# FFN attention: probability transposes moved from TensorE to the DMA crossbar as scaled fp16 halves, with the SP queue's early loads and output stores re-ordered around them

A Trainium2 kernel in raw Bass, reviewed for correctness before it was run.

## The reference

~~~python
import numpy as np
import jax
import jax.numpy as jnp
def _softmax(x, axis=-1):
    return jax.nn.softmax(x, axis=axis)
def _gelu(x):
    return jax.nn.gelu(x, approximate=True)
def _silu(x):
    return jax.nn.silu(x)
def _sigmoid(x):
    return jax.nn.sigmoid(x)
def _layernorm(x, axis=-1, eps=1e-05):
    m = jnp.mean(x, axis=axis, keepdims=True)
    v = jnp.var(x, axis=axis, keepdims=True)
    return (x - m) / jnp.sqrt(v + eps)
def _scatter_add(tgt, idx, src, axis=0):
    return tgt.at[idx].add(src)
def _segment_sum(src, seg, n):
    return jax.ops.segment_sum(src, seg, n)
kernel_name = 'mk_macaron_d1_jaxref_r8_08ded8'
def setup_inputs(seed: int=0):
    np.random.seed(seed)
    _w = jnp.asarray
    def _L0_attn_setup():
        import jax, jax.numpy as jnp
        import numpy as np
        B, SQ, HIDDEN = (2, 256, 256)
        HEADS, GROUPS, KVC = (16, 4, 128)
        HPG = HEADS // GROUPS
        LAYER_INDEX = 1
        SCALE = KVC ** (-0.5)
        key = jax.random.key(seed)
        k1, k2, k3, k4 = jax.random.split(key, 4)
        return {'x': jax.random.normal(k1, (B, SQ, HIDDEN), jnp.float32), 'w_q': jax.random.normal(k2, (HIDDEN, HEADS * KVC), jnp.float32) * 0.02, 'w_kv': jax.random.normal(k3, (HIDDEN, 2 * GROUPS * KVC), jnp.float32) * 0.02, 'w_dense': jax.random.normal(k4, (HEADS * KVC, HIDDEN), jnp.float32) * 0.02}
    _L0_attn_in = _L0_attn_setup()
    def _L0_ffn_setup():
        import jax, jax.numpy as jnp
        import numpy as np
        MIN_EXPERTS = 2
        NEG_INF = -1000000000.0
        def _l2norm(x, axis):
            return x / jnp.maximum(jnp.linalg.norm(x, axis=axis, keepdims=True), 1e-12)
        def _ste(x):
            return x + jax.lax.stop_gradient((x > 0).astype(x.dtype) - x)
        def _forward(hidden_states, sim_matrix, gates, q_proj, k_proj, v_proj, o_proj):
            B, T, C = hidden_states.shape
            E = gates.shape[0]
            H = q_proj.shape[-1]
            x = hidden_states.reshape(B * T, C)
            logits = _l2norm(x, -1) @ _l2norm(sim_matrix, 0) - jax.nn.sigmoid(gates)
            gated = jax.nn.relu(logits)
            mask = _ste(gated)
            inactive = jnp.sum(mask, axis=1) == 0
            fb_idx = jax.lax.top_k(logits, MIN_EXPERTS)[1]
            fb_mask = jnp.max(jax.nn.one_hot(fb_idx, E, dtype=mask.dtype), axis=1)
            mask = jnp.where(inactive[:, None] & (fb_mask > 0), jnp.ones_like(mask), mask)
            masked_logits = jnp.where(mask > 0, gated, jnp.full_like(gated, NEG_INF))
            probs = jax.nn.softmax(masked_logits, axis=-1)
            w = probs * (mask > 0)
            def mix(proj):
                pe = jnp.einsum('nc,ech->neh', x, proj)
                return jnp.einsum('ne,neh->nh', w, pe).reshape(B, T, H)
            q, k, v = (mix(q_proj), mix(k_proj), mix(v_proj))
            scale = 1.0 / jnp.sqrt(jnp.asarray(H, dtype=q.dtype))
            scores = jnp.einsum('bqh,bkh->bqk', q, k) * scale
            causal = jnp.tril(jnp.ones((T, T), dtype=bool))
            scores = jnp.where(causal[None], scores, jnp.full_like(scores, NEG_INF))
            attn = jax.nn.softmax(scores, axis=-1)
            ao = jnp.einsum('bqk,bkh->bqh', attn, v).reshape(B * T, H)
            wa = jnp.einsum('ne,nh->enh', w, ao)
            out = jnp.einsum('enh,ehc->nc', wa, o_proj)
            return out.reshape(B, T, C)
        key = jax.random.key(seed)
        ks = jax.random.split(key, 6)
        B, T, C, H, E = (4, 256, 256, 128, 16)
        xavier_qkv = float(np.sqrt(2.0 / (C + H)))
        return {'hidden_states': jax.random.normal(ks[0], (B, T, C), dtype=jnp.float32), 'sim_matrix': jax.random.normal(ks[1], (C, E), dtype=jnp.float32), 'gates': jnp.full((E,), -6.0, dtype=jnp.float32), 'q_proj': jax.random.normal(ks[2], (E, C, H), dtype=jnp.float32) * xavier_qkv, 'k_proj': jax.random.normal(ks[3], (E, C, H), dtype=jnp.float32) * xavier_qkv, 'v_proj': jax.random.normal(ks[4], (E, C, H), dtype=jnp.float32) * xavier_qkv, 'o_proj': jax.random.normal(ks[5], (E, H, C), dtype=jnp.float32) * xavier_qkv}
    _L0_ffn_in = _L0_ffn_setup()
    _d = {'L0_attn_x': _L0_attn_in['x'], 'L0_attn_w_q': _L0_attn_in['w_q'], 'L0_attn_w_kv': _L0_attn_in['w_kv'], 'L0_attn_w_dense': _L0_attn_in['w_dense'], 'L0_ffn_sim_matrix': _L0_ffn_in['sim_matrix'], 'L0_ffn_gates': _L0_ffn_in['gates'], 'L0_ffn_q_proj': _L0_ffn_in['q_proj'], 'L0_ffn_k_proj': _L0_ffn_in['k_proj'], 'L0_ffn_v_proj': _L0_ffn_in['v_proj'], 'L0_ffn_o_proj': _L0_ffn_in['o_proj']}
    _x0 = _d['L0_attn_x']
    _d['L0_attn_x'] = jax.random.normal(jax.random.fold_in(jax.random.key(seed), 1), (8, 512, 256), dtype=_x0.dtype)
    del _x0
    return _d
def reference(L0_attn_x, L0_attn_w_q, L0_attn_w_kv, L0_attn_w_dense, L0_ffn_sim_matrix, L0_ffn_gates, L0_ffn_q_proj, L0_ffn_k_proj, L0_ffn_v_proj, L0_ffn_o_proj):
    def _L0_attn_ref(x, w_q, w_kv, w_dense):
        import jax, jax.numpy as jnp
        import numpy as np
        B, SQ, HIDDEN = (2, 256, 256)
        HEADS, GROUPS, KVC = (16, 4, 128)
        HPG = HEADS // GROUPS
        LAYER_INDEX = 1
        SCALE = KVC ** (-0.5)
        b, sq, _ = x.shape
        sk = sq
        q = jnp.einsum('bsh,he->bse', x, w_q).reshape(b, sq, GROUPS, HPG, KVC)
        kv = jnp.einsum('bsh,he->bse', x, w_kv)
        k, v = jnp.split(kv, 2, axis=-1)
        k = k.reshape(b, sk, GROUPS, KVC)
        v = v.reshape(b, sk, GROUPS, KVC)
        scores = jnp.einsum('bqgpd,bkgd->bgqpk', q, k) * (SCALE / LAYER_INDEX)
        scores = scores.astype(jnp.float32) * LAYER_INDEX
        causal = jnp.arange(sq)[:, None] >= jnp.arange(sk)[None, :]
        scores = jnp.where(causal[None, None, :, None, :], scores, -jnp.inf)
        probs = jax.nn.softmax(scores, axis=-1).astype(x.dtype)
        ctx = jnp.einsum('bgqpk,bkgd->bqgpd', probs, v).reshape(b, sq, HEADS * KVC)
        return jnp.einsum('bse,eh->bsh', ctx, w_dense)
    def _L0_ffn_ref(hidden_states, sim_matrix, gates, q_proj, k_proj, v_proj, o_proj):
        import jax, jax.numpy as jnp
        import numpy as np
        MIN_EXPERTS = 2
        NEG_INF = -1000000000.0
        def _l2norm(x, axis):
            return x / jnp.maximum(jnp.linalg.norm(x, axis=axis, keepdims=True), 1e-12)
        def _ste(x):
            return x + jax.lax.stop_gradient((x > 0).astype(x.dtype) - x)
        def _forward(hidden_states, sim_matrix, gates, q_proj, k_proj, v_proj, o_proj):
            B, T, C = hidden_states.shape
            E = gates.shape[0]
            H = q_proj.shape[-1]
            x = hidden_states.reshape(B * T, C)
            logits = _l2norm(x, -1) @ _l2norm(sim_matrix, 0) - jax.nn.sigmoid(gates)
            gated = jax.nn.relu(logits)
            mask = _ste(gated)
            inactive = jnp.sum(mask, axis=1) == 0
            fb_idx = jax.lax.top_k(logits, MIN_EXPERTS)[1]
            fb_mask = jnp.max(jax.nn.one_hot(fb_idx, E, dtype=mask.dtype), axis=1)
            mask = jnp.where(inactive[:, None] & (fb_mask > 0), jnp.ones_like(mask), mask)
            masked_logits = jnp.where(mask > 0, gated, jnp.full_like(gated, NEG_INF))
            probs = jax.nn.softmax(masked_logits, axis=-1)
            w = probs * (mask > 0)
            def mix(proj):
                pe = jnp.einsum('nc,ech->neh', x, proj)
                return jnp.einsum('ne,neh->nh', w, pe).reshape(B, T, H)
            q, k, v = (mix(q_proj), mix(k_proj), mix(v_proj))
            scale = 1.0 / jnp.sqrt(jnp.asarray(H, dtype=q.dtype))
            scores = jnp.einsum('bqh,bkh->bqk', q, k) * scale
            causal = jnp.tril(jnp.ones((T, T), dtype=bool))
            scores = jnp.where(causal[None], scores, jnp.full_like(scores, NEG_INF))
            attn = jax.nn.softmax(scores, axis=-1)
            ao = jnp.einsum('bqk,bkh->bqh', attn, v).reshape(B * T, H)
            wa = jnp.einsum('ne,nh->enh', w, ao)
            out = jnp.einsum('enh,ehc->nc', wa, o_proj)
            return out.reshape(B, T, C)
        return _forward(hidden_states, sim_matrix, gates, q_proj, k_proj, v_proj, o_proj)
    x = L0_attn_x
    x = x + 0.5 * _L0_ffn_ref(_layernorm(x, axis=-1), L0_ffn_sim_matrix, L0_ffn_gates, L0_ffn_q_proj, L0_ffn_k_proj, L0_ffn_v_proj, L0_ffn_o_proj)
    x = x + _L0_attn_ref(_layernorm(x, axis=-1), L0_attn_w_q, L0_attn_w_kv, L0_attn_w_dense)
    x = x + 0.5 * _L0_ffn_ref(_layernorm(x, axis=-1), L0_ffn_sim_matrix, L0_ffn_gates, L0_ffn_q_proj, L0_ffn_k_proj, L0_ffn_v_proj, L0_ffn_o_proj)
    return x
_drawn_inputs = setup_inputs
def setup_inputs(seed=0):
    import zlib
    import numpy as np
    out = dict(_drawn_inputs(seed))
    spreads = {'L0_ffn_gates': (-6.0, 0.6)}
    factors = {'L0_attn_w_q': 8.0,
     'L0_ffn_sim_matrix': 3.716,
     'L0_ffn_q_proj': 8.0,
     'L0_ffn_k_proj': 8.0,
     'L0_ffn_v_proj': 3.191,
     'L0_ffn_o_proj': 3.233}
    for name, (base, spread) in spreads.items():
        noise = np.random.default_rng([zlib.crc32(name.encode()), seed]).standard_normal(out[name].shape)
        drawn = base * np.exp(spread * noise) if base else spread * noise
        out[name] = jnp.asarray(drawn.astype(out[name].dtype))
    for name, factor in factors.items():
        out[name] = (out[name] * factor).astype(out[name].dtype)
    return out
~~~

## The kernel before

This version passed the check below.

Parts that the change does not touch are left out, as marked.

~~~python
import math
from contextlib import ExitStack
import concourse.bass as bass
from concourse import mybir
ALU = mybir.AluOpType
ACT = mybir.ActivationFunctionType
AX = mybir.AxisListType
F32 = mybir.dt.float32
F32R = mybir.dt.float32r
BF16 = mybir.dt.bfloat16
F16 = mybir.dt.float16
P = 128
B, SEQ, C = 8, 512, 256
CK = C // P
QT = SEQ // P
TILES = B * QT
E, H = 16, 128
HEADS, GROUPS, D = 16, 4, 128
PER = HEADS // GROUPS
LN_EPS = 1e-5
NORM_MIN = 1e-12
SCALE = float(H) ** -0.5
MASKED = -1e30
BIGGEST = 3e38
QKV = 3 * H
OG = E // 2
WIDE = QKV + 2 * E
RING = 4
STAGE_MIX, MIX_IN_FLIGHT = 10, 4
STAGE_OUT, OUT_IN_FLIGHT = 4, 2
AHEAD = 3
LATE_OUT = 7
EARLY_LO = (14, 15)
ON_POOL = (5, 7, 13)
class Resident:
    pass
def reach(eng, sem, value):
    if not isinstance(value, int) or value > 0:
        eng.wait_ge(sem, value)
def settle(eng):
    eng.nop(nofuse=True)
def tile_of(x, T):
    if isinstance(T, int):
        return x[:, T, :]
# ... lines 45 to 47 left out
HL = 2
K_COLS = GROUPS * D
Q_COLS = 1024
EARLY = 8
LATE = 4
class AttentionWeights:
    def __init__(self, nc, ctx, w_q, w_kv, w_dense):
# ... lines 55 to 62 left out
        self.loaded = [ctx.enter_context(nc.semaphore(f"aw_loaded{i}")) for i in range(EARLY)]
        self.hi = ctx.enter_context(nc.semaphore("aw_hi"))
        self.lo = ctx.enter_context(nc.semaphore("aw_lo"))
        self.lo_pool = ctx.enter_context(nc.semaphore("aw_lo_pool"))
# ... lines 67 to 71 left out
    def place(self, nc, at, small):
# ... lines 73 to 79 left out
        for name, shape in self.shapes().items():
# ... lines 81 to 84 left out
            self.end[name] = at
    def parts(self, n, dst=None, stage=None):
        _, name, k, col, width = self.pieces[n]
        dst = self.early[name] if dst is None else dst
        stage = self.raw[n] if n < EARLY else stage[:, (n - EARLY) % (LATE - 1)]
        return stage[:, 0:width], dst[:, 0, k, col:col + width], dst[:, 1, k, col:col + width]
    def wait_loaded(self, eng, n):
        eng.wait_ge(self.loaded[n % EARLY], 16 * (n // EARLY + 1))
    def split_hi(self, act, n, dst=None, stage=None):
        raw, hi, _ = self.parts(n, dst, stage)
        self.wait_loaded(act, n)
        act.activation(hi, raw, ACT.Copy).then_inc(self.hi, 1)
    def split_lo(self, dve, n):
        raw, hi, lo = self.parts(n)
        dve.wait_ge(self.hi, n + 1)
        dve.tensor_tensor(lo, raw, as_f32(hi), ALU.subtract).then_inc(self.lo, 1)
    def split_lo_pool(self, pool, n, dst=None, stage=None):
        raw, hi, lo = self.parts(n, dst, stage)
        pool.wait_ge(self.hi, n + 1)
        pool.tensor_tensor(lo, raw, as_f32(hi), ALU.subtract).then_inc(self.lo_pool, 1)
class Constants:
    def __init__(self, nc, ctx, m):
        def sb(n, shape):
            return ctx.enter_context(nc.sbuf_tensor(n, shape, F32))
        def sem(n):
            return ctx.enter_context(nc.semaphore(n))
# ... lines 111 to 122 left out
    def load(self, sp, sim_matrix, gates):
        sp.dma_start(self.sim[:], sim_matrix.rearrange("(k p) e -> p k e", p=P)).then_inc(self.loaded, 16)
        sp.dma_start(self.gate[:], gates.partition_broadcast(P)).then_inc(self.loaded, 16)
    def fill(self, pool, ones):
        m, filled = self.m, self.filled
# ... lines 128 to 135 left out
        pool.affine_select(out=m.causal[:, SEQ - P:], in_=m.causal[:, SEQ - P:], compare_op=ALU.is_ge, fill=MASKED, base=0,
                           pattern=[[-1, P]], channel_multiplier=1).then_inc(filled, 1)
        pool.tensor_scalar(m.rank[:], m.rank_i[:], 1.0 / 64, None, ALU.mult).then_inc(filled, 1)
        pool.wait_ge(filled, 8)
    def inverse_norm(self, pool):
        pool.wait_ge(self.copied, 1)
        pool.tensor_scalar(self.norm[:], self.norm[:], NORM_MIN ** 2, None, ALU.max).then_inc(self.clamped, 1)
        pool.wait_ge(self.clamped, 1)
        pool.tensor_tensor(self.rnorm[:], self.norm[:], self.m.power[:, 0:E], ALU.pow).then_inc(self.powered, 1)
# ... lines 145 to 150 left out
    def squares(self, dve):
        dve.wait_ge(self.loaded, 32)
        dve.tensor_tensor(self.sq[:], self.sim[:], self.sim[:], ALU.mult).then_inc(self.squared, 1)
    def sigmoids(self, dve):
        dve.wait_ge(self.gexp, 1)
        dve.tensor_scalar(self.gate[:], self.gate[:], 1.0, None, ALU.add).then_inc(self.gsum, 1)
        dve.wait_ge(self.gsum, 1)
        dve.reciprocal(self.m.sig[:], self.gate[:]).then_inc(self.gsum, 1)
# ... lines 159 to 173 left out
    def gate_exps(self, act):
        act.wait_ge(self.loaded, 32)
        act.activation(self.gate[:], self.gate[:], ACT.Exp, scale=-1.0).then_inc(self.gexp, 1)
    def split_hi(self, act):
        act.wait_ge(self.unit, 1)
        for k in range(CK):
            act.activation(self.m.simw[:, k, 0:E], self.simn[:, k], ACT.Copy).then_inc(self.hi, 1)
def ffn_slots(eng, slot):
    for T in range(TILES + 2):
        slot(T, T % QT)
def inside(T, lag):
    return not isinstance(T, int) or 0 <= T - lag < TILES
def mix_bank(T, e):
    return (e if not inside(T, 2) else e + e // 2) % RING
def out_bank(T, g):
    return (g if not inside(T, 0) else 3 * g + 2) % RING
def lo_of(n):
    if n in ON_POOL:
        return "pool", ON_POOL.index(n) + 1
    return "dve", n + 1 - sum(i < n for i in ON_POOL)
def ffn(nc, m, name, aw, sim_matrix, gates, q_proj, k_proj, v_proj, o_proj, x_in, out):
    with ExitStack() as ctx:
        def sb(n, shape, dt=F32):
            return ctx.enter_context(nc.sbuf_tensor(f"{name}_{n}", shape, dt))
        def ps(n):
            return ctx.enter_context(nc.psum_tensor(f"{name}_{n}", [P, 512], F32))
        def sem(n):
            return ctx.enter_context(nc.semaphore(f"{name}_{n}"))
        def mix_half(e, half):
# ... lines 203 to 205 left out
            return wm[:, at:at + CK * QKV].rearrange("p (k n) -> p k n", k=CK)
        def gate_columns(columns):
            return wm[:, 0:CK * WIDE].rearrange("p (k n) -> p k n", k=CK)[:, :, columns]
        at = nc.sbuf_base
        wm = sb("mix_weights", [P, CK * WIDE + (2 * E - 1) * CK * QKV], F32R)
        wo = sb("out_weights", [P, OG, 2, 2 * C], F32R)
        stage_mix = nc.alloc_sbuf_tensor_at(f"{name}_mix_stage", [P, STAGE_MIX, CK * QKV], F32,
                                            offset=nc.sbuf_base - 4 * OG * 2 * 2 * C)
        stage_out = sb("out_stage", [P, STAGE_OUT, 2 * C])
        stats = sb("ln_stats", [P, 2, 6])
        mv = sb("ln_mean_var", [P, 2, 2])
        var_eps = sb("ln_var_eps", [P, 1])
        rstd = sb("ln_rstd", [P, 2])
        y = sb("y", [P, 2, C])
        y_sq = sb("y_squares", [P, C])
        y_ss = sb("y_sum_squares", [P, 2])
        y_ss_min = sb("y_ss_clamped", [P, 1])
        y_rn = sb("y_rnorm", [P, 2])
        yT = sb("yT", [P, 2, 2, C], F32R)
# ... lines 225 to 242 left out
        g_rsum = sb("gate_rsum", [P, 1])
        w = sb("w", [P, QT, E])
        w_out = sb("w_out", [P, 2, E])
        acc = sb("mix_sums", [P, 2, 2, QKV])
        qkv = sb("qkv", [P, QKV])
        qT = sb("qT", [P, 2, P], F32R)
        kT = sb("kT", [P, QT, 2, P], F32R)
        v = sb("v", [P, QT, 2, H], F32R)
        s_bias = sb("score_bias", [P, 1])
        prob = sb("prob", [P, SEQ])
        p_sum = sb("prob_sum", [P, 1])
        p_rsum = sb("prob_rsum", [P, 1])
        pT = sb("probT", [P, QT, 2, P], F32R)
        av_half = sb("av_half", [P, P])
        av = sb("av", [P, P])
        avT = sb("avT", [P, 2, 2, P], F32R)
        odd = sb("out_odd", [P, 2, C])
        ring = [ps(f"ring{i}") for i in range(RING)]
        head = ps("first_expert")
        tr = ps("transposes")
        sc = ps("scores")
        pt = ps("probs_av")
# ... lines 265 to 274 left out
        yT_tr, yT_hi, yT_lo = sem("yT_tr"), sem("yT_hi"), sem("yT_lo")
        sim_in, head_ready, dot_read, logit_done, top_done = sem("sim_in"), sem("head_rdy"), sem("dot_read"), sem("logit"), sem("top")
        pool_gate, key_top_done, g_exp_done = sem("pool_gate"), sem("key_top"), sem("g_exp")
        kept_done, rsum_done, w_done, w_out_done = sem("kept"), sem("g_rsum"), sem("w"), sem("w_out")
        mix_ready, mix_done, out_ready, out_done = sem("mix_rdy"), sem("mix_done"), sem("out_rdy"), sem("out_done")
        merged, v_hi, v_lo = sem("merged"), sem("v_hi"), sem("v_lo")
        qk_tr, qk_hi, qk_lo = sem("qk_tr"), sem("qk_hi"), sem("qk_lo")
        scores_ready, sbias_done, exp_done = sem("scores_rdy"), sem("sbias"), sem("exp")
        p_rsum_done = sem("p_rsum")
        pt_tr, pt_hi, pt_lo, av_ready = sem("pt_tr"), sem("pt_hi"), sem("pt_lo"), sem("av_rdy")
        av_half_done, av_done, av_hi, av_lo = sem("av_half"), sem("av"), sem("av_hi"), sem("av_lo")
        x_merged = sem("x_merged")
        if out is not None:
            stored = sem("stored")
        NORMED = TILES + QT if aw else TILES
        block = ctx.enter_context(nc.Block())
        def staged(eng, n):
            if n < E:
                rounds = nth * E // MIX_IN_FLIGHT + n // MIX_IN_FLIGHT + 1
# ... lines 294 to 297 left out
        def hi_done(eng, n):
            eng.wait_ge(w_hi, nth * (E + OG) + n + 1)
        def split_done(eng, n):
            where, count = lo_of(n)
            if where == "pool":
                eng.wait_ge(w_lo_pool, nth * len(ON_POOL) + count)
            else:
                eng.wait_ge(w_lo, nth * (E + OG - len(ON_POOL)) + count)
        def last_tile_past(eng, size):
            eng.wait_ge(mix_ready, (E - 1) * (TILES - 1) + -(-size // (8 * CK * QKV)) - 1)
        def early_split_hi(act, n):
            last_tile_past(act, aw.end[aw.pieces[n][1]] - at)
# ... lines 310 to 322 left out
        def _(sp):
# ... lines 324 to 353 left out
            for e in range(3, E):
                load_mix(e)
            for g in range(STAGE_OUT):
                load_out(g)
            if const:
                for b in range(1, B):
                    load_x(sp, x_rest, b * QT, (b + 1) * QT)
            for g in range(STAGE_OUT, OG):
                load_out(g)
            if aw:
                for n in range(EARLY):
                    if n == 0:
                        split_done(sp, E + OG - 2)
                        split_done(sp, E + OG - 1)
                    if n == 2:
                        last_tile_past(sp, aw.first_end)
                    if n == EARLY - 2:
                        last_tile_past(sp, aw.second_end)
                    src, _, _, _, width = aw.pieces[n]
                    raw = aw.parts(n)[0]
                    sp.dma_start(raw, src).then_inc(aw.loaded[n % EARLY], 16)
            if out is not None:
                out_rows = out.rearrange("b (t p) c -> b p t c", p=P)
                with sp.Fori(0, B) as b:
                    sp.wait_ge(x_merged, b * QT + QT)
                    sp.dma_start(out_rows[bass.ds(b, 1)].rearrange("a p t c -> p (a t) c"),
                                 m.x[:, bass.ds(b * QT, QT), :]).then_inc(stored, 16)
                sp.wait_ge(stored, 16 * B)
        @block.tensor
        def _(pe):
            def bank_free(T, i):
                p = i - RING if i != RING or not inside(T, 0) else -RING
                if not inside(T, 2):
                    reach(pe, mix_done, E * T + p + 1)
                elif not inside(T, 0) and (T > TILES or p >= 0):
                    pe.wait_ge(out_done, OG * (T - 2) + p + 1)
                elif p < 0:
                    if p == -1 and not inside(T, 0):
                        pe.wait_ge(out_done, OG * (T - 2))
                    else:
                        pe.wait_ge(mix_done, E * T + (-1, -1, 0, 1)[p])
                elif p % 3 == 2:
                    pe.wait_ge(out_done, OG * (T - 2) + p // 3 + 1)
                else:
                    pe.wait_ge(mix_done, E * T + p - p // 3 + 1)
# ... lines 399 to 434 left out
            def transpose_qk(T, t):
                pe.wait_ge(merged, 2 * T + 1)
                pe.wait_ge(yT_lo, (T + 3) if inside(T + 2, 0) else TILES)
                for i in range(2):
                    last = pe.transpose(tr[:, i * P:(i + 1) * P], qkv[:, i * H:(i + 1) * H], m.ident[:])
# ... lines 440 to 444 left out
                out_ap = sc[:, 0:n].rearrange("p (j k) -> p j k", k=P)
                for i, (h, kh) in enumerate(((0, 0), (1, 0), (0, 1))):
                    last = pe.matmul(out_ap, qT[:, h], kT[:, 0:t + 1, kh], start=(i == 0), stop=(i == 2))
                last.then_inc(scores_ready, 1)
            def transpose_probs(T, t):
                pe.wait_ge(exp_done, T + 1)
                reach(pe, av_done, T)
                for j in range(t + 1):
                    last = pe.transpose(pt[:, j * P:(j + 1) * P], prob[:, j * P:(j + 1) * P], m.ident[:])
                last.then_inc(pt_tr, 1)
            def attend(T, t):
                pe.wait_ge(pt_hi, T + 1)
                pe.wait_ge(pt_lo, T + 1)
                pe.wait_ge(v_lo, T + 1)
                for j in range(t + 1):
                    for half in range(2):
                        last = pe.matmul(pt[:, 0:2 * P], v[:, j, half], pT[:, j].rearrange("p h q -> p (h q)"),
                                         start=(j == 0 and half == 0), stop=(j == t and half == 1))
                last.then_inc(av_ready, 1)
            def project(T, t, g, bank):
                if g == 0:
                    pe.wait_ge(av_lo, T + 1)
# ... lines 467 to 472 left out
            def slot(T, t):
                for e in range(E):
                    if inside(T, 0) and e > 0:
                        mix(T, t, e)
                    if e % 2 and inside(T, 2):
                        project(T - 2, (t + 2) % QT, e // 2, ring[out_bank(T, e // 2)])
                    if e == 0 and inside(T, -1):
                        transpose_y(T + 1, (t + 1) % QT)
                    if e == 2 and inside(T, -1):
                        mix_first(T + 1, (t + 1) % QT)
                    if e == 4 and inside(T, 1):
                        transpose_qk(T - 1, (t + 3) % QT)
                    if e == 6 and inside(T, 1):
                        scores(T - 1, (t + 3) % QT)
                    if e == 9 and inside(T, 1):
                        transpose_probs(T - 1, (t + 3) % QT)
                    if e == 12 and inside(T, 1):
                        attend(T - 1, (t + 3) % QT)
            if const:
                const.sums(pe, sc[:, 0:E], odd[:, 0, 0:P])
                pe.wait_ge(const.filled, 8)
            transpose_y(0, 0)
            mix_first(0, 0)
            ffn_slots(pe, slot)
        @block.vector
        def _(dve):
            def ln_stats(T, t):
# ... lines 500 to 503 left out
                if T >= TILES:
                    dve.wait_ge(x_merged, T - TILES + 1)
                dve.bn_stats(stats[:, t % 2], tile_of(m.x, T % TILES)).then_inc(stats_done, 1)
            def ln_aggregate(T, t):
                dve.wait_ge(stats_done, T + 1)
# ... lines 509 to 511 left out
            def ln_apply(T, t):
# ... lines 513 to 517 left out
                dve.tensor_scalar(into, tile_of(m.x, T % TILES), mv[:, t % 2, 0:1], rstd[:, t % 2:t % 2 + 1],
                                  ALU.subtract, ALU.mult).then_inc(y_done, 1)
            def split_y(T, t):
                dve.wait_ge(yT_hi, T + 1)
                dve.tensor_tensor(yT[:, t % 2, 1], tr[:, 0:C], as_f32(yT[:, t % 2, 0]), ALU.subtract).then_inc(yT_lo, 1)
            def gate_dot(T, t):
                dve.wait_ge(head_ready, T + 1)
# ... lines 525 to 527 left out
            def gate_logit(T, t):
# ... lines 529 to 531 left out
                dve.scalar_tensor_tensor(logit[:], dot[:], y_rn[:, t % 2:t % 2 + 1], m.sig[:],
                                         ALU.mult, ALU.subtract).then_inc(logit_done, 1)
            def gate_top(T, t):
                dve.wait_ge(logit_done, 3 * T + 2)
# ... lines 536 to 541 left out
            def gate_kept(T, t):
                dve.wait_ge(pool_gate, 9 * T + 9)
                dve.wait_ge(g_exp_done, T + 1)
                dve.tensor_tensor(g_kept[:], g_exp[:], chosen[:], ALU.mult).then_inc(kept_done, 1)
            def gate_sum(T, t):
                dve.wait_ge(kept_done, T + 1)
# ... lines 548 to 551 left out
            def gate_weights(T, t):
                dve.wait_ge(rsum_done, T + 1)
                dve.tensor_scalar(w[:, t], g_kept[:], g_rsum[:, 0:1], None, ALU.mult).then_inc(w_done, 1)
            def sum_mix(T, t, e):
                into = acc[:, t % 2, e % 2]
# ... lines 557 to 567 left out
                if e < 2:
                    dve.tensor_scalar(into, bank[:, 0:QKV], w[:, t, e:e + 1], None, ALU.mult).then_inc(mix_done, 1)
                else:
                    dve.scalar_tensor_tensor(into, bank[:, 0:QKV], w[:, t, e:e + 1], into,
                                             ALU.mult, ALU.add).then_inc(mix_done, 1)
            def sum_output(T, t, g, bank):
                dve.wait_ge(out_ready, OG * T + g + 1)
                if g == 0:
                    dve.wait_ge(w_out_done, T + 1)
                    dve.wait_ge(merged, 2 * T + 1)
                else:
                    dve.wait_ge(out_done, OG * T + g)
                x = tile_of(m.x, T)
                wt = w_out[:, t % 2]
                dve.scalar_tensor_tensor(x, bank[:, 0:C], wt[:, 2 * g:2 * g + 1], x, ALU.mult, ALU.add)
                if g == 0:
                    dve.tensor_scalar(odd[:, t % 2], bank[:, C:2 * C], wt[:, 1:2], None, ALU.mult).then_inc(out_done, 1)
                else:
                    dve.scalar_tensor_tensor(odd[:, t % 2], bank[:, C:2 * C], wt[:, 2 * g + 1:2 * g + 2], odd[:, t % 2],
                                             ALU.mult, ALU.add).then_inc(out_done, 1)
            def split_qk(T, t):
                dve.wait_ge(qk_hi, T + 1)
                dve.tensor_tensor(qT[:, 1], tr[:, 0:P], as_f32(qT[:, 0]), ALU.subtract)
                dve.tensor_tensor(kT[:, t, 1], tr[:, P:2 * P], as_f32(kT[:, t, 0]), ALU.subtract).then_inc(qk_lo, 1)
            def score_max(T, t):
                n = (t + 1) * P
                dve.wait_ge(scores_ready, T + 1)
                reach(dve, pt_tr, T)
                settle(dve)
                dve.tensor_tensor_reduce(prob[:, 0:n], sc[:, 0:n], m.causal[:, SEQ - n:], -SCALE, BIGGEST,
                                         ALU.add, ALU.min, s_bias[:]).then_inc(sbias_done, 1)
            def split_probs(T, t):
                n = (t + 1) * P
                dve.wait_ge(pt_hi, T + 1)
                dve.tensor_tensor(pT[:, 0:t + 1, 1], pt[:, 0:n].rearrange("p (j q) -> p j q", q=P),
                                  as_f32(pT[:, 0:t + 1, 0]), ALU.subtract).then_inc(pt_lo, 1)
            def prob_rsum(T, t):
                dve.wait_ge(exp_done, T + 1)
                dve.reciprocal(p_rsum[:], p_sum[:]).then_inc(p_rsum_done, 1)
            def output_weights(T, t):
                dve.wait_ge(p_rsum_done, T + 1)
                dve.tensor_scalar(w_out[:, t % 2], w[:, t], p_rsum[:, 0:1], 0.5, ALU.mult, ALU.mult).then_inc(w_out_done, 1)
            def sum_av(T, t):
                dve.wait_ge(av_ready, T + 1)
                dve.tensor_copy(av_half[:], pt[:, P:2 * P]).then_inc(av_half_done, 1)
                reach(dve, av_lo, T)
                dve.wait_ge(av_half_done, T + 1)
                dve.tensor_tensor(av[:], pt[:, 0:P], av_half[:], ALU.add).then_inc(av_done, 1)
            def split_weights(n):
                if n in ON_POOL:
                    return
                raw, hi, lo = weight_halves(n)
                hi_done(dve, n)
                dve.tensor_tensor(lo, raw, as_f32(hi), ALU.subtract).then_inc(w_lo, 1)
            def slot(T, t):
                nxt, prev, nn = (t + 1) % QT, (t + 3) % QT, (t + 2) % QT
                for e in range(E):
# ... lines 625 to 651 left out
                        if e == 13:
                            gate_sum(T + 1, nxt)
                        if e == 14:
                            gate_rsum(T + 1, nxt)
                        if e == 15:
                            gate_weights(T + 1, nxt)
                    if inside(T, 1):
                        if e == 4:
                            split_qk(T - 1, prev)
                        if e == 7:
                            score_max(T - 1, prev)
                        if e == 9:
                            prob_rsum(T - 1, prev)
                        if e == 10:
                            split_probs(T - 1, prev)
                        if e == 11:
                            output_weights(T - 1, prev)
                        if e == 13:
                            sum_av(T - 1, prev)
                    if aw and T == TILES and e in EARLY_LO:
                        aw.split_lo(dve, EARLY - 2 + EARLY_LO.index(e))
            if const:
                const.squares(dve)
            ln_stats(0, 0)
            ln_aggregate(0, 0)
            if const:
                const.copy_sums(dve, sc[:, 0:E])
# ... lines 679 to 701 left out
        def _(act):
# ... lines 703 to 707 left out
            def split_y(T, t):
                act.wait_ge(yT_tr, T + 1)
                act.activation(yT[:, t % 2, 0], tr[:, 0:C], ACT.Copy).then_inc(yT_hi, 1)
            def split_qk(T, t):
                act.wait_ge(qk_tr, T + 1)
                act.activation(qT[:, 0], tr[:, 0:P], ACT.Copy)
                act.activation(kT[:, t, 0], tr[:, P:2 * P], ACT.Copy).then_inc(qk_hi, 1)
            def gate_exp(T, t):
                act.wait_ge(pool_gate, 9 * T + 3)
                reach(act, kept_done, T)
                act.activation(g_exp[:], gated[:], ACT.Exp, bias=neg_max[:, 0:1]).then_inc(g_exp_done, 1)
            def exponentials(T, t):
                n = (t + 1) * P
                act.wait_ge(sbias_done, T + 1)
                reach(act, p_rsum_done, T)
                act.activation(prob[:, 0:n], prob[:, 0:n], ACT.Exp, bias=s_bias[:, 0:1], scale=-1.0,
                               accum_out=p_sum[:, 0:1]).then_inc(exp_done, 1)
            def split_probs(T, t):
                n = (t + 1) * P
                act.wait_ge(pt_tr, T + 1)
                act.activation(pT[:, 0:t + 1, 0], pt[:, 0:n].rearrange("p (j q) -> p j q", q=P), ACT.Copy).then_inc(pt_hi, 1)
            def split_weights(n):
                raw, hi, lo = weight_halves(n)
                staged(act, n)
                if n == E:
                    split_done(act, E - 1)
                    split_done(act, ON_POOL[-1])
                act.activation(hi, raw, ACT.Copy).then_inc(w_hi, 1)
            def slot(T, t):
                for e in range(E):
                    if e == 0 and inside(T, -1):
                        split_y(T + 1, (t + 1) % QT)
                    if split_at(T, e) is not None:
                        split_weights(split_at(T, e))
                    if e == 4 and inside(T, 1):
                        split_qk(T - 1, (t + 3) % QT)
                    if e == 5 and inside(T, -2):
                        y_squares(T + 2, (t + 2) % QT)
                    if e == 6 and inside(T, -1):
                        gate_exp(T + 1, (t + 1) % QT)
                    if e == 7 and inside(T, 1):
                        exponentials(T - 1, (t + 3) % QT)
                    if e == 9 and inside(T, 1):
                        split_probs(T - 1, (t + 3) % QT)
                    if aw and T == TILES - 1 and e >= E - LATE:
                        early_split_hi(act, e - (E - LATE))
                    if aw and T == TILES and e < EARLY - LATE:
                        early_split_hi(act, LATE + e)
            if const:
                const.gate_exps(act)
            y_squares(0, 0)
            split_y(0, 0)
            if const:
                const.split_hi(act)
                act.wait_ge(const.lo, 1)
            act.activation(gate_columns(slice(QKV, WIDE)), as_f32(m.simw[:]), ACT.Copy).then_inc(sim_in, 1)
            split_weights(0)
            split_weights(1)
# ... lines 766 to 770 left out
        def _(pool):
            def ln_rstd(T, t):
                pool.wait_ge(mv_done, T + 1)
                reach(pool, rstd_done, T)
                settle(pool)
                pool.tensor_scalar(var_eps[:], mv[:, t % 2, 1:2], LN_EPS, None, ALU.add).then_inc(var_done, 1)
                pool.wait_ge(var_done, T + 1)
                reach(pool, y_done, T - 1)
                pool.tensor_tensor(rstd[:, t % 2:t % 2 + 1], var_eps[:], m.power[:, 0:1], ALU.pow).then_inc(rstd_done, 1)
            def y_rnorm(T, t):
                pool.wait_ge(ss_done, T + 1)
                reach(pool, rn_done, T)
                settle(pool)
                pool.tensor_scalar(y_ss_min[:], y_ss[:, t % 2:t % 2 + 1], NORM_MIN ** 2, None, ALU.max).then_inc(ss_min_done, 1)
                pool.wait_ge(ss_min_done, T + 1)
                reach(pool, logit_done, 3 * (T - 2) + 2)
                pool.tensor_tensor(y_rn[:, t % 2:t % 2 + 1], y_ss_min[:], m.power[:, 0:1], ALU.pow).then_inc(rn_done, 1)
            def gate_choice(T, t):
# ... lines 789 to 792 left out
                settle(pool)
                pool.tensor_scalar(idle[:], top[:, 0:1], 0.0, None, ALU.is_le).then_inc(pool_gate, 1)
                pool.tensor_scalar(neg_max[:], top[:, 0:1], 0.0, -1.0, ALU.max, ALU.mult).then_inc(pool_gate, 1)
                pool.tensor_scalar(gated[:], logit[:], 0.0, None, ALU.max).then_inc(pool_gate, 1)
                pool.tensor_scalar(at_second[:], logit[:], top[:, 1:2], None, ALU.is_ge)
                pool.tensor_scalar(at_first[:], logit[:], top[:, 0:1], None, ALU.is_ge).then_inc(pool_gate, 1)
                pool.wait_ge(pool_gate, n + 4)
                pool.tensor_tensor(at_rank[:], at_second[:], m.rank[:], ALU.mult).then_inc(pool_gate, 1)
                pool.wait_ge(pool_gate, n + 5)
                pool.tensor_tensor(key[:], at_rank[:], at_first[:], ALU.add).then_inc(pool_gate, 1)
                pool.tensor_scalar(active[:], logit[:], 0.0, None, ALU.is_gt).then_inc(pool_gate, 1)
            def gate_chosen(T, t):
                n = 9 * T
                pool.wait_ge(key_top_done, T + 1)
                pool.wait_ge(pool_gate, n + 7)
                settle(pool)
                pool.tensor_scalar(fallback[:], key[:], key_top[:, 1:2], idle[:, 0:1], ALU.is_ge, ALU.mult).then_inc(pool_gate, 1)
                pool.wait_ge(pool_gate, n + 8)
                pool.tensor_tensor(chosen[:], fallback[:], active[:], ALU.add).then_inc(pool_gate, 1)
# ... lines 812 to 815 left out
                pool.tensor_tensor(qkv[:, 0:2 * H], a[:, 0, 0:2 * H], a[:, 1, 0:2 * H], ALU.add).then_inc(merged, 1)
                reach(pool, v_lo, T)
                pool.tensor_tensor(qkv[:, 2 * H:], a[:, 0, 2 * H:], a[:, 1, 2 * H:], ALU.add).then_inc(merged, 1)
            def split_v(T, t):
                pool.wait_ge(merged, 2 * T + 2)
                settle(pool)
                pool.tensor_copy(v[:, t, 0], qkv[:, 2 * H:]).then_inc(v_hi, 1)
                pool.wait_ge(v_hi, T + 1)
                pool.tensor_tensor(v[:, t, 1], qkv[:, 2 * H:], as_f32(v[:, t, 0]), ALU.subtract).then_inc(v_lo, 1)
            def split_av(T, t):
                pool.wait_ge(av_done, T + 1)
                settle(pool)
                pool.tensor_copy(avT[:, t % 2, 0], av[:]).then_inc(av_hi, 1)
                pool.wait_ge(av_hi, T + 1)
                pool.tensor_tensor(avT[:, t % 2, 1], av[:], as_f32(avT[:, t % 2, 0]), ALU.subtract).then_inc(av_lo, 1)
            def merge_x(T, t):
                pool.wait_ge(out_done, OG * T + OG)
                x = tile_of(m.x, T)
                pool.tensor_tensor(x, x, odd[:, t % 2], ALU.add).then_inc(x_merged, 1)
            def split_weights(n):
                raw, hi, lo = weight_halves(n)
                hi_done(pool, n)
                pool.tensor_tensor(lo, raw, as_f32(hi), ALU.subtract).then_inc(w_lo_pool, 1)
            def slot(T, t):
                nxt, prev, nn = (t + 1) % QT, (t + 3) % QT, (t + 2) % QT
# ... lines 841 to 852 left out
                    y_rnorm(T + 2, nn)
                if beginning:
                    split_weights(ON_POOL[2])
                if inside(T, -1):
                    gate_chosen(T + 1, nxt)
                if aw and T == TILES:
                    for n in range(LATE):
                        aw.split_lo_pool(pool, n)
                if inside(T, 1):
                    split_av(T - 1, prev)
                if aw and T == TILES:
                    for n in range(LATE, EARLY - 2):
                        aw.split_lo_pool(pool, n)
                if inside(T, 2):
                    merge_x(T - 2, nn)
            if const:
                const.fill(pool, odd[:, 0, 0:P])
            ln_rstd(0, 0)
            if const:
                const.inverse_norm(pool)
            y_rnorm(0, 0)
            ln_rstd(1, 1)
            gate_choice(0, 0)
            gate_chosen(0, 0)
            y_rnorm(1, 1)
            ffn_slots(pool, slot)
PAIR_STEP = 4 * P
LONG_COLS = 14 * P
SHORT_COLS = 6 * P
LAST_LAG = 4
PROB_SCALE = 2.0 ** 15
PROB_AT = (0, P, 3 * P, 6 * P)
PROB_COLS = 10 * P
def projections(h):
    if h == 14:
        return {"B": ("q", 15), "C": ("z", 0), "E": ("z", 1)}
    if h == 15:
        return {"C": ("q", 0), "E": ("k", 0)}
    extra = {0: {"C": ("v", 0, 0)}, 1: {"C": ("v", 0, 1)}, 2: {"C": ("v", 0, 2), "E": ("v", 0, 3)}, 3: {"C": ("k", 1)},
             4: {"E": ("v", 1, 0)}, 5: {"E": ("v", 1, 1)}, 6: {"E": ("v", 1, 2)}, 7: {"C": ("k", 2)},
             8: {"E": ("v", 1, 3)}, 11: {"C": ("k", 3)}}
    return {"B": ("q", h + 1)} | extra.get(h, {})
PROLOGUE = [("z", 0), ("z", 1), ("q", 0), ("k", 0)]
NEXT_ITEM = [("z", 0), ("z", 1), ("q", 0), ("k", 0)]
USES = [(h, place, what) for h in range(HEADS) for place, what in sorted(projections(h).items())]
ITEM_USES = len(USES)
# ... lines 899 to 922 left out
def attention(nc, m, aw):
    with ExitStack() as ctx:
        def sb(n, shape, dt=F32):
            return ctx.enter_context(nc.sbuf_tensor(f"attn_{n}", shape, dt))
        def ps(n):
            return ctx.enter_context(nc.psum_tensor(f"attn_{n}", [P, 512], F32))
        def sem(n):
            return ctx.enter_context(nc.semaphore(f"attn_{n}"))
# ... lines 931 to 988 left out
        def pair_columns(pair):
            at, to = HL * PROB_AT[2 * pair], HL * (PROB_AT[2 * pair + 1] + (2 * pair + 2) * P)
            return prob[:, at:to]
        def turned(n, pair):
            return turned_long[:, n % 2] if pair else turned_short[:, n % 3]
        def landed(n, i):
# ... lines 995 to 1016 left out
        def _(sp):
            for n in range(EARLY, EARLY + LATE):
                if n == EARLY + LATE - 1:
                    sp.wait_ge(aw.lo_pool, EARLY - 2 + 1)
                sp.dma_start(aw.parts(n, wd, stage)[0].rearrange("p (h c) -> p h c", c=C),
                             aw.pieces[n][0]).then_inc(aw.loaded[n % EARLY], 16)
# ... lines 1023 to 1142 left out
        def _(dve):
            def layer_norm(b, t):
                T = (b - 1) * QT + t
# ... lines 1146 to 1150 left out
            def layer_norm_apply(b, t):
                T = (b - 1) * QT + t
# ... lines 1153 to 1294 left out
        def _(pool):
            def ln_rstd(b, t):
                T = (b - 1) * QT + t
# ... lines 1298 to 1334 left out
def program(nc, inputs, out):
    x_in, w_q, w_kv, w_dense, sim_matrix, gates, q_proj, k_proj, v_proj, o_proj = inputs
    with ExitStack() as ctx:
        def sb(n, shape, dt=F32):
            return ctx.enter_context(nc.sbuf_tensor(n, shape, dt))
# ... lines 1340 to 1348 left out
        m.mix_loaded = [ctx.enter_context(nc.semaphore(f"mix_loaded{i}")) for i in range(MIX_IN_FLIGHT)]
        m.out_loaded = [ctx.enter_context(nc.semaphore(f"out_loaded{i}")) for i in range(OUT_IN_FLIGHT)]
        m.w_hi, m.w_lo, m.w_lo_pool = [ctx.enter_context(nc.semaphore(n)) for n in ("w_hi", "w_lo", "w_lo_pool")]
# ... lines 1352 to 1355 left out
_INS = ["L0_attn_x", "L0_attn_w_q", "L0_attn_w_kv", "L0_attn_w_dense", "L0_ffn_sim_matrix", "L0_ffn_gates",
        "L0_ffn_q_proj", "L0_ffn_k_proj", "L0_ffn_v_proj", "L0_ffn_o_proj"]
def kernel(**inputs):
# ... lines 1359 to 1364 left out
    for name in _INS:
        a = _np.ascontiguousarray(inputs[name])
        arrays[f"in_{name}_dram"] = a
        args.append(nc.dram_tensor(f"in_{name}_dram", a.shape, _mybir.dt.from_np(a.dtype), kind="ExternalInput").ap())
    out = nc.dram_tensor("out_0_dram", (B, SEQ, C), F32, kind="ExternalOutput").ap()
# ... lines 1370 to 1373 left out
~~~

## The change

For tiles 1 to 30 of each FFN the softmax probabilities are no longer transposed on TensorE and split out of PSUM. ScalarE and VectorE write them as two fp16 halves scaled by 2^15, SP turns both halves with one DMA transpose, and GpSimd casts the result into the F32R operand `pT`. The scale is taken back in `w_out`. The new buffers alias `prob` and `pT` so no SBUF is added, and the SP program interleaves the transposes with the attention-weight loads and the output stores.

~~~diff
--- before.py
+++ after.py
@@ -31,8 +31,9 @@
 AHEAD = 3
 LATE_OUT = 7
 EARLY_LO = (14, 15)
 ON_POOL = (5, 7, 13)
+PROB_SCALE = 2.0 ** 15
 class Resident:
     pass
 def reach(eng, sem, value):
     if not isinstance(value, int) or value > 0:
@@ -186,8 +187,10 @@
 def mix_bank(T, e):
     return (e if not inside(T, 2) else e + e // 2) % RING
 def out_bank(T, g):
     return (g if not inside(T, 0) else 3 * g + 2) % RING
+def by_dma(T):
+    return 0 < T < TILES - 1
 def lo_of(n):
     if n in ON_POOL:
         return "pool", ON_POOL.index(n) + 1
     return "dve", n + 1 - sum(i < n for i in ON_POOL)
@@ -211,8 +214,12 @@
         wo = sb("out_weights", [P, OG, 2, 2 * C], F32R)
         stage_mix = nc.alloc_sbuf_tensor_at(f"{name}_mix_stage", [P, STAGE_MIX, CK * QKV], F32,
                                             offset=nc.sbuf_base - 4 * OG * 2 * 2 * C)
         stage_out = sb("out_stage", [P, STAGE_OUT, 2 * C])
+        turned = nc.alloc_sbuf_tensor_at(f"{name}_prob_turned", [P, 2 * SEQ], F16, offset=nc.sbuf_base)
+        prob = sb("prob", [P, SEQ])
+        prob16 = nc.alloc_sbuf_tensor_at(f"{name}_prob_halves", [P, QT, 2, P], F16, offset=nc.sbuf_base)
+        pT = sb("probT", [P, QT, 2, P], F32R)
         stats = sb("ln_stats", [P, 2, 6])
         mv = sb("ln_mean_var", [P, 2, 2])
         var_eps = sb("ln_var_eps", [P, 1])
         rstd = sb("ln_rstd", [P, 2])
@@ -248,12 +255,10 @@
         qT = sb("qT", [P, 2, P], F32R)
         kT = sb("kT", [P, QT, 2, P], F32R)
         v = sb("v", [P, QT, 2, H], F32R)
         s_bias = sb("score_bias", [P, 1])
-        prob = sb("prob", [P, SEQ])
         p_sum = sb("prob_sum", [P, 1])
         p_rsum = sb("prob_rsum", [P, 1])
-        pT = sb("probT", [P, QT, 2, P], F32R)
         av_half = sb("av_half", [P, P])
         av = sb("av", [P, P])
         avT = sb("avT", [P, 2, 2, P], F32R)
         odd = sb("out_odd", [P, 2, C])
@@ -280,9 +285,10 @@
         merged, v_hi, v_lo = sem("merged"), sem("v_hi"), sem("v_lo")
         qk_tr, qk_hi, qk_lo = sem("qk_tr"), sem("qk_hi"), sem("qk_lo")
         scores_ready, sbias_done, exp_done = sem("scores_rdy"), sem("sbias"), sem("exp")
         p_rsum_done = sem("p_rsum")
-        pt_tr, pt_hi, pt_lo, av_ready = sem("pt_tr"), sem("pt_hi"), sem("pt_lo"), sem("av_rdy")
+        pt_free, pt_hi, pt_lo, av_ready = sem("prob_free"), sem("pt_hi"), sem("pt_lo"), sem("av_rdy")
+        t_landed = sem("prob_landed")
         av_half_done, av_done, av_hi, av_lo = sem("av_half"), sem("av"), sem("av_hi"), sem("av_lo")
         x_merged = sem("x_merged")
         if out is not None:
             stored = sem("stored")
@@ -359,26 +365,40 @@
                 for b in range(1, B):
                     load_x(sp, x_rest, b * QT, (b + 1) * QT)
             for g in range(STAGE_OUT, OG):
                 load_out(g)
-            if aw:
-                for n in range(EARLY):
-                    if n == 0:
-                        split_done(sp, E + OG - 2)
-                        split_done(sp, E + OG - 1)
-                    if n == 2:
-                        last_tile_past(sp, aw.first_end)
-                    if n == EARLY - 2:
-                        last_tile_past(sp, aw.second_end)
-                    src, _, _, _, width = aw.pieces[n]
-                    raw = aw.parts(n)[0]
-                    sp.dma_start(raw, src).then_inc(aw.loaded[n % EARLY], 16)
+            def turn_probs(T):
+                columns = 2 * (T % QT + 1) * P
+                sp.wait_ge(pt_lo, T + 1)
+                sp.dma_start_transpose(turned[:, 0:columns].rearrange("p (j q) -> p j q", q=P),
+                                       prob16[:].rearrange("p j h k -> p (j h k)")[:, 0:columns]).then_inc(t_landed, 16)
+            def load_early(n):
+                if n == 0:
+                    split_done(sp, E + OG - 2)
+                    split_done(sp, E + OG - 1)
+                if n == 2:
+                    last_tile_past(sp, aw.first_end)
+                if n == EARLY - 2:
+                    last_tile_past(sp, aw.second_end)
+                src, _, _, _, width = aw.pieces[n]
+                sp.dma_start(aw.parts(n)[0], src).then_inc(aw.loaded[n % EARLY], 16)
             if out is not None:
                 out_rows = out.rearrange("b (t p) c -> b p t c", p=P)
-                with sp.Fori(0, B) as b:
-                    sp.wait_ge(x_merged, b * QT + QT)
-                    sp.dma_start(out_rows[bass.ds(b, 1)].rearrange("a p t c -> p (a t) c"),
-                                 m.x[:, bass.ds(b * QT, QT), :]).then_inc(stored, 16)
+            def store(b):
+                sp.wait_ge(x_merged, b * QT + QT)
+                sp.dma_start(out_rows[b], m.x[:, b * QT:b * QT + QT, :]).then_inc(stored, 16)
+            for T in range(1, TILES - 1):
+                if aw and T == TILES - 2:
+                    for n in range(EARLY - 2):
+                        load_early(n)
+                turn_probs(T)
+                if out is not None and T > QT and T % QT == 1:
+                    store((T - QT) // QT)
+            if aw:
+                load_early(EARLY - 2)
+                load_early(EARLY - 1)
+            if out is not None:
+                store(B - 1)
                 sp.wait_ge(stored, 16 * B)
         @block.tensor
         def _(pe):
             def bank_free(T, i):
@@ -450,12 +470,16 @@
                 pe.wait_ge(exp_done, T + 1)
                 reach(pe, av_done, T)
                 for j in range(t + 1):
                     last = pe.transpose(pt[:, j * P:(j + 1) * P], prob[:, j * P:(j + 1) * P], m.ident[:])
-                last.then_inc(pt_tr, 1)
+                last.then_inc(pt_free, 1)
             def attend(T, t):
-                pe.wait_ge(pt_hi, T + 1)
-                pe.wait_ge(pt_lo, T + 1)
+                if by_dma(T):
+                    pe.wait_ge(pt_free, T + 1)
+                    pe.wait_ge(av_done, T)
+                else:
+                    pe.wait_ge(pt_hi, T + 1)
+                    pe.wait_ge(pt_lo, T + 1)
                 pe.wait_ge(v_lo, T + 1)
                 for j in range(t + 1):
                     for half in range(2):
                         last = pe.matmul(pt[:, 0:2 * P], v[:, j, half], pT[:, j].rearrange("p h q -> p (h q)"),
@@ -481,13 +505,13 @@
                     if e == 2 and inside(T, -1):
                         mix_first(T + 1, (t + 1) % QT)
                     if e == 4 and inside(T, 1):
                         transpose_qk(T - 1, (t + 3) % QT)
-                    if e == 6 and inside(T, 1):
+                    if inside(T, 1) and e == (5 if by_dma(T - 1) else 6):
                         scores(T - 1, (t + 3) % QT)
-                    if e == 9 and inside(T, 1):
+                    if e == 9 and inside(T, 1) and not by_dma(T - 1):
                         transpose_probs(T - 1, (t + 3) % QT)
-                    if e == 12 and inside(T, 1):
+                    if inside(T, 1) and e == (13 if by_dma(T - 1) else 12):
                         attend(T - 1, (t + 3) % QT)
             if const:
                 const.sums(pe, sc[:, 0:E], odd[:, 0, 0:P])
                 pe.wait_ge(const.filled, 8)
@@ -591,23 +615,28 @@
                 dve.tensor_tensor(kT[:, t, 1], tr[:, P:2 * P], as_f32(kT[:, t, 0]), ALU.subtract).then_inc(qk_lo, 1)
             def score_max(T, t):
                 n = (t + 1) * P
                 dve.wait_ge(scores_ready, T + 1)
-                reach(dve, pt_tr, T)
+                reach(dve, pt_free, T)
                 settle(dve)
                 dve.tensor_tensor_reduce(prob[:, 0:n], sc[:, 0:n], m.causal[:, SEQ - n:], -SCALE, BIGGEST,
                                          ALU.add, ALU.min, s_bias[:]).then_inc(sbias_done, 1)
             def split_probs(T, t):
                 n = (t + 1) * P
                 dve.wait_ge(pt_hi, T + 1)
                 dve.tensor_tensor(pT[:, 0:t + 1, 1], pt[:, 0:n].rearrange("p (j q) -> p j q", q=P),
                                   as_f32(pT[:, 0:t + 1, 0]), ALU.subtract).then_inc(pt_lo, 1)
+            def prob16_low(T, t):
+                n = (t + 1) * P
+                dve.wait_ge(pt_hi, T + 1)
+                dve.scalar_tensor_tensor(prob16[:, 0:t + 1, 1], prob[:, 0:n].rearrange("p (j k) -> p j k", k=P), PROB_SCALE,
+                                         prob16[:, 0:t + 1, 0], ALU.mult, ALU.subtract).then_inc(pt_lo, 1)
             def prob_rsum(T, t):
                 dve.wait_ge(exp_done, T + 1)
                 dve.reciprocal(p_rsum[:], p_sum[:]).then_inc(p_rsum_done, 1)
             def output_weights(T, t):
                 dve.wait_ge(p_rsum_done, T + 1)
-                dve.tensor_scalar(w_out[:, t % 2], w[:, t], p_rsum[:, 0:1], 0.5, ALU.mult, ALU.mult).then_inc(w_out_done, 1)
+                dve.tensor_scalar(w_out[:, t % 2], w[:, t], p_rsum[:, 0:1], 0.5 / PROB_SCALE if by_dma(T) else 0.5, ALU.mult, ALU.mult).then_inc(w_out_done, 1)
             def sum_av(T, t):
                 dve.wait_ge(av_ready, T + 1)
                 dve.tensor_copy(av_half[:], pt[:, P:2 * P]).then_inc(av_half_done, 1)
                 reach(dve, av_lo, T)
@@ -657,17 +686,19 @@
                             gate_weights(T + 1, nxt)
                     if inside(T, 1):
                         if e == 4:
                             split_qk(T - 1, prev)
-                        if e == 7:
+                        if e == (6 if by_dma(T - 1) else 7):
                             score_max(T - 1, prev)
+                        if e == 8 and by_dma(T - 1):
+                            prob16_low(T - 1, prev)
                         if e == 9:
                             prob_rsum(T - 1, prev)
-                        if e == 10:
+                        if e == 10 and not by_dma(T - 1):
                             split_probs(T - 1, prev)
                         if e == 11:
                             output_weights(T - 1, prev)
-                        if e == 13:
+                        if e == (14 if by_dma(T - 1) else 13):
                             sum_av(T - 1, prev)
                     if aw and T == TILES and e in EARLY_LO:
                         aw.split_lo(dve, EARLY - 2 + EARLY_LO.index(e))
             if const:
@@ -723,10 +754,16 @@
                 act.activation(prob[:, 0:n], prob[:, 0:n], ACT.Exp, bias=s_bias[:, 0:1], scale=-1.0,
                                accum_out=p_sum[:, 0:1]).then_inc(exp_done, 1)
             def split_probs(T, t):
                 n = (t + 1) * P
-                act.wait_ge(pt_tr, T + 1)
+                act.wait_ge(pt_free, T + 1)
                 act.activation(pT[:, 0:t + 1, 0], pt[:, 0:n].rearrange("p (j q) -> p j q", q=P), ACT.Copy).then_inc(pt_hi, 1)
+            def prob16_high(T, t):
+                n = (t + 1) * P
+                act.wait_ge(exp_done, T + 1)
+                act.wait_ge(av_ready, T)
+                act.activation(prob16[:, 0:t + 1, 0], prob[:, 0:n].rearrange("p (j k) -> p j k", k=P), ACT.Copy,
+                               scale=PROB_SCALE).then_inc(pt_hi, 1)
             def split_weights(n):
                 raw, hi, lo = weight_halves(n)
                 staged(act, n)
                 if n == E:
@@ -744,11 +781,13 @@
                     if e == 5 and inside(T, -2):
                         y_squares(T + 2, (t + 2) % QT)
                     if e == 6 and inside(T, -1):
                         gate_exp(T + 1, (t + 1) % QT)
-                    if e == 7 and inside(T, 1):
+                    if inside(T, 1) and e == (6 if by_dma(T - 1) else 7):
                         exponentials(T - 1, (t + 3) % QT)
-                    if e == 9 and inside(T, 1):
+                    if e == 7 and inside(T, 1) and by_dma(T - 1):
+                        prob16_high(T - 1, (t + 3) % QT)
+                    if e == 9 and inside(T, 1) and not by_dma(T - 1):
                         split_probs(T - 1, (t + 3) % QT)
                     if aw and T == TILES - 1 and e >= E - LATE:
                         early_split_hi(act, e - (E - LATE))
                     if aw and T == TILES and e < EARLY - LATE:
@@ -821,8 +860,13 @@
                 settle(pool)
                 pool.tensor_copy(v[:, t, 0], qkv[:, 2 * H:]).then_inc(v_hi, 1)
                 pool.wait_ge(v_hi, T + 1)
                 pool.tensor_tensor(v[:, t, 1], qkv[:, 2 * H:], as_f32(v[:, t, 0]), ALU.subtract).then_inc(v_lo, 1)
+            def cast_turned(T, t):
+                pool.wait_ge(t_landed, 16 * T)
+                pool.wait_ge(av_ready, T)
+                pool.tensor_copy(pT[:, 0:t + 1].rearrange("p j h q -> p (j h q)"),
+                                 turned[:, 0:2 * (t + 1) * P]).then_inc(pt_free, 1)
             def split_av(T, t):
                 pool.wait_ge(av_done, T + 1)
                 settle(pool)
                 pool.tensor_copy(avT[:, t % 2, 0], av[:]).then_inc(av_hi, 1)
@@ -858,8 +902,10 @@
                 if aw and T == TILES:
                     for n in range(LATE):
                         aw.split_lo_pool(pool, n)
                 if inside(T, 1):
+                    if by_dma(T - 1):
+                        cast_turned(T - 1, prev)
                     split_av(T - 1, prev)
                 if aw and T == TILES:
                     for n in range(LATE, EARLY - 2):
                         aw.split_lo_pool(pool, n)
@@ -879,9 +925,8 @@
 PAIR_STEP = 4 * P
 LONG_COLS = 14 * P
 SHORT_COLS = 6 * P
 LAST_LAG = 4
-PROB_SCALE = 2.0 ** 15
 PROB_AT = (0, P, 3 * P, 6 * P)
 PROB_COLS = 10 * P
 def projections(h):
     if h == 14:
~~~

## The check

The check is the build for the chip, then a run in the instruction-level simulator with its race detector on. The run must end, and the outputs must be finite and agree with the reference within bounds. The ways it can end:

A. it passes
B. a data race: two accesses to the same memory (SBUF, PSUM or DRAM) that nothing orders, a PSUM bank conflict among them
C. a semaphore race: a wait that different increments can meet, or an increment or clear that is not ordered with a wait and can change what the wait sees
D. deadlock or hang: instructions wait on each other for ever, whether the build finds the cycle, the simulator stops, or the run times out
E. NaN or inf turns up in an output or on the way
F. wrong values: finite, but they differ from the reference by more than the check allows
G. a read of memory that was never written or still holds another tile's data, or an access out of bounds
H. the build refuses the kernel: no space, an operand or instruction that the hardware rules do not allow, or a check of the builder such as low-precision accumulation
I. the chip stops the program with an error

## The review, before the run

**Region A: `prob` (2048 B) and `turned` (1024 fp16, 2048 B).**
- `score_max(T)` overwrites the previous `turned` after `reach(dve, pt_free, T)`. Count T on `pt_free` is `cast_turned(T-1)`, or TensorE's transposes when T=1.
- The DMA overwrites `prob` after `pt_lo >= T+1`. VectorE's read carries that increment, and ScalarE's read precedes it through `pt_hi`.
- Tile 31 returns to TensorE. Its `score_max` waits for 31, which is `cast_turned(30)`. Safe.

**Region B: `pT` (4096 B) and `prob16` (its first 2048 B).**
- `prob16_high(T)` waits `av_ready >= T`, so `attend(T-1)` has finished reading. `prob16_low` inherits this through `pt_hi`.
- `cast_turned(T)` overwrites `prob16` only after `t_landed >= 16*T`, so the transpose has read it.
- For tile 31, ScalarE's `split_probs` waits `pt_free >= 32`, which TensorE raises after `attend(30)`. Safe.

**Semaphores.**
- `pt_free` has two producers: TensorE for counts 1 and 32, GpSimd for 2 to 31.
- GpSimd's first increment follows `t_landed`, `pt_lo`, `pt_hi`, `exp_done` and `score_max(1)`, which waited for 1.
- TensorE's last follows `exp_done >= 32`, hence `score_max(31)`, which waited for 31. No wait can be met by the wrong increment.
- `t_landed`: transpose T+1 needs `score_max(T+1)`, hence `cast_turned(T)`, so one transpose is in flight. T starts at 1, so 16*T is exact.
- `pt_hi` and `pt_lo` each keep one engine and one increment per tile.

**PSUM `pt`.** With no transposes, `attend(T)` itself waits `av_done >= T`, so both `sum_av(T-1)` reads are over.

**`kT` and `v` reuse.** `scores` moves earlier. `attend` at e=13 still precedes `mix(T,14)` and `mix(T,15)`. GpSimd's `split_av(T-1)` still finishes before the next slot's `split_v`.

**Deadlock in the slot order.**
- `attend(T-1)` at TensorE e=13 needs GpSimd's cast, which stands after `gate_chosen(T+1)`. `gate_kept` must precede `gate_sum` at e=13, so VectorE supplies what GpSimd needs without the result of `attend`. `sum_av` is at e=14.
- VectorE now blocks at e=8 on ScalarE e=7, behind `y_squares(T+2)` and `gate_exp(T+1)`. The hidden `ln_apply` and `gate_top` positions must be at e=8 or earlier. The old `prob_rsum` at e=9 already forced at most 9, and ScalarE's e=5 and e=6 placements suggest less.
- SP reaches `turn_probs(1)` after `load_out(7)`, which needs split E+3. `project(0, ..., 3)` needs that split by e=7 of slot 2, before `attend(1)`.

**The place that deserves the least trust** is SP at T=30. `load_early(2..5)` waits `last_tile_past(aw.first_end)` in front of `turn_probs(30)`, while `attend(30)` sits at e=13 of slot 31. It is safe if `first_end` needs at most `mix(31,13)`, which is 14 × 6144 = 86016 bytes. If the early pieces are K and V (512 columns) and Q (1024 columns) per k, destinations take about 49152 bytes and all raw pieces at most 24576, so 73728 in total. Pieces 6 and 7 come after the transpose.

**Stores.** T=5, 9, ..., 29 store b=0 to 6, and `store(B - 1)` adds the eighth: 128 increments against `16 * B`. `store(0)` needs `merge_x(3)` in slot 5, before the transpose of slot 6.

**Layout and build.** `turned` is [k, (j h), q], which matches `pT` [k, j, h, q]. All 2(t+1)·128 columns are written before they are read. The Trainium skill's page "DMA: Bandwidth & Descriptors" asks HWDGE, a 2-byte dtype, an SBUF destination and 32-byte alignment. SP and F16 satisfy the first two. The buffers follow `wm`, `wo` and `stage_out`, all multiples of 32 bytes. The start `at` is not shown, but the visible constants have row sizes that are multiples of 64.

**Numerics.** Probabilities are at most 1, so the high half is at most 32768, below fp16's 65504. Two halves keep about 22 bits. `0.5 / PROB_SCALE` applies exactly to tiles 1 to 30, and `p_sum` stays unscaled. A flipped gate near a zero logit in the second FFN is one amplification.

Chances: A 0.84, B 0.03, C 0.02, D 0.05, E 0.005, F 0.02, G 0.01, H 0.02, I 0.005.

Forecast: A

## The result

The version passed the check. It also gave the right result on a Trainium2 chip.

## Why

Each of the two byte ranges that the change aliases has a semaphore chain between its last reader and its next writer, and SP never waits for work that stands behind its own next transpose. No earlier try is shown. The slips below are not run.

**`prob` and `turned`, 2048 bytes each at one address.**
- SP's `sp.wait_ge(pt_lo, T + 1)` follows VectorE's last read of `prob`. ScalarE's read came earlier, through `pt_hi`.
- The next `score_max` overwrites `turned` only after `reach(dve, pt_free, T)`. Count T is `cast_turned(T-1)`, or TensorE's transposes for T = 1.
- Had the transpose waited for `pt_hi` instead, it would overwrite `prob` while `prob16_low` could still be reading it.

**`prob16`, the first 2048 of the 4096 bytes of `pT`.**
- ScalarE's `act.wait_ge(av_ready, T)` keeps `prob16_high(T)` behind `attend(T-1)`, the last reader of `pT`.
- `pool.wait_ge(t_landed, 16 * T)` keeps the cast behind the DMA that reads `prob16`. Tiles start at 1, so the full sum after tile T is 16·T.
- ScalarE's wait spells out an order that the chain already gives: on VectorE `sum_av(T-1)` waits for the same `av_ready` count before `score_max(T)`, on which `exp_done` depends.

**`pt_free`, raised by two engines.** TensorE gives count 1 (tile 0), GpSimd gives 2 to 31 (tiles 1 to 30), and TensorE gives 32 (tile 31). GpSimd's first increment depends on `score_max(1)`, which waited for count 1. TensorE's last depends on `score_max(31)`, which waited for 31. No wait can be met out of turn.

**PSUM `pt`.** The `av_done` wait that stood in `transpose_probs` is repeated in `attend` as `pe.wait_ge(av_done, T)`. It keeps the matmuls of tile T off `pt` while `sum_av(T-1)` reads it. Here too the chain already gives the order: GpSimd's `split_av(T-1)` waits for the same `av_done` count before `cast_turned(T)`, whose increment `attend(T)` waits for.

**SP order.**
- On GpSimd in slot 5, `cast_turned(4)` stands before `split_av(4)`, which stands before `merge_x(3)`. On SP, `turn_probs(4)` stands before `store(0)`, which follows `turn_probs(5)`.
- With `store(0)` ahead of `turn_probs(4)`, SP would wait for `merge_x(3)` while GpSimd, stopped earlier at `cast_turned(4)`, waited for that transpose: a deadlock.
- At the end, TensorE has `mix(31, 13)`, then `attend(30)`, then `mix(31, 14)`. Any `mix_ready` count that SP waits for ahead of `turn_probs(30)` must be met by `mix(31, 13)`, which means an end at or below 14 × 6144 = 86016 bytes.
- `load_early(EARLY - 2)` and `load_early(EARLY - 1)` stand after that transpose. If `aw.second_end` lies above 86016, moving them in front would deadlock. The printed lines do not give the two ends.

**Numbers.** The exponentials are taken relative to the row's maximum, so a probability is at most 1 and the scaled high half at most 32768. A factor of 2^16 would reach 65536, above fp16's largest finite 65504. The scale leaves through `0.5 / PROB_SCALE if by_dma(T) else 0.5`, with the same `by_dma` that chose the path; a plain 0.5 would make those tiles' FFN output 32768 times too large. The crossbar gives [k, (j h), q], the order of `pT`, and exactly the columns written for tile T are turned and cast.

**Not settled.** The positions of `ln_apply` and `gate_top` in VectorE's slot, and the placement of the early attention weights beside the moved `prob` and `pT`, are in lines left out. The passing run covers them only as a whole. The margin to the error bound is not shown.

## On a chip

A simulator pass leaves open how the crossbar transpose behaves on silicon: the Trainium skill's "DMA: Bandwidth & Descriptors" says that two transposing streams in flight together can silently corrupt both outputs. In the printed FFN code only SP issues DMA transposes, and `score_max` waiting for `pt_free` keeps at most one in flight. The Trainium2 run also gave the right result; it does not show how much timing margin there is.

## The review in hindsight

The review forecast A, and the result is A. The deciding steps were the two lists for the aliased bytes, each closed by a quoted wait, the proof that the two producers of `pt_free` cannot swap turns, and the bound "14 × 6144 = 86016 bytes" set against the order of `mix(31,13)` and `attend(30)`.

Two steps were thinner than they sound. "73728 in total" rests on guessed piece sizes, since the placement lines are left out; the run agrees with the conclusion but does not confirm that figure. "Two halves keep about 22 bits" holds only while the low half stays clear of fp16's subnormal floor. For very small probabilities the relative precision drops, and the sound argument is the absolute error, about 2^-24 divided by 2^15 if fp16 subnormals are kept, which the review did not work out.

The review also did not ask whether moving `prob` and `pT` next to `stage_out` brings them under the early weight pieces. The lines that decide it are left out.

## What to carry to other kernels

When a step moves from a compute engine to a DMA queue, list everything else that queue waits for, and check that none of those waits needs work standing behind the consumer of the next DMA. When two buffers share bytes, name for each direction the last reader and the wait that holds the next writer, at the first and last trip as well. For a semaphore that changes producer between trips, check that each hand-over increment depends on a wait for the previous count.
